# A change to a kernel

A Trainium2 kernel in raw Bass. Each change is traced through the code before it is run; then its result is given, and at the end why.

## The inputs

From the reference program:

~~~python
kernel_name = 'mk_flamingo_gated_d2_seqx_r4_8d3de0'
~~~

The reference program's inputs, by name, type and shape:

~~~text
x: float32 [16, 256, 256]
ctx_1024: float32 [16, 256, 256]
g_xattn: float32 [2]
g_ffn: float32 [2]
L0_xattn_Wq: float32 [256, 256]
L0_xattn_Wk: float32 [256, 256]
L0_xattn_Wv: float32 [256, 256]
L0_ffn_gate_w: float32 [32, 256]
L0_ffn_e_bias: float32 [32]
L0_ffn_up_w: float32 [32, 128, 256]
L0_ffn_down_w: float32 [32, 256, 128]
L0_ffn_shared_up_w: float32 [512, 256]
L0_ffn_shared_down_w: float32 [256, 512]
L1_xattn_wq: float32 [256, 256]
L1_xattn_bq: float32 [256]
L1_xattn_wk: float32 [256, 256]
L1_xattn_bk: float32 [256]
L1_xattn_wv: float32 [256, 256]
L1_xattn_bv: float32 [256]
L1_xattn_wo: float32 [256, 256]
L1_xattn_bo: float32 [256]
L1_ffn_W_fc: float32 [1024, 256]
L1_ffn_W_proj: float32 [256, 1024]
~~~

## The kernel

This version passes the check below. Parts that the changes do not touch are left out, as marked.

~~~python
from contextlib import ExitStack
import numpy as np
import concourse.bass as bass
from concourse import mybir
F32 = mybir.dt.float32
F16 = mybir.dt.float16
ALU = mybir.AluOpType
ACT = mybir.ActivationFunctionType
AX_X = mybir.AxisListType.X
P = 128
NB, SEQ, D = 16, 256, 256
DT = D // P
PAIR = 2
T = PAIR * SEQ
TT = T // P
GROUPS = NB // PAIR
EXPERTS, SHARED = 32, 4
CHUNKS = EXPERTS + SHARED
FC = 8
TOP_GROUPS, TOP_K = 4, 6
EXPERT_GROUPS = 8
ROUTED_SCALE = 2.5
HEADS, HD = 16, 16
STEPS, BETA, THRESHOLD = 5, 0.9, 1.0
EPS = 1e-5
SX = 16.0
SW = 256.0
SR = 8.0
SV = 16.0
SM = 16.0
SF = 1.0 / 16.0
BIG = 1.0e30
WEIGHTS = {}
def pack(part, sizes):
    at = 0
    for name, n in sizes:
        WEIGHTS[name] = (part, at, n)
        at += n
    return at
STAGES = 3
_cols = (pack(0, (("wq0", DT * D), ("wk0", DT * D), ("wv0", DT * D), ("gate", DT * EXPERTS),
# ... lines 42 to 44 left out
ROUNDS = (7, 2)
STAGE = tuple(-(-c // (r * STAGES)) for c, r in zip(_cols, ROUNDS))
WCOLS = tuple(n * r * STAGES for n, r in zip(STAGE, ROUNDS))
CONSTS = {}
CCOLS = 0
# ... lines 50 to 53 left out
HEAD = 4
class Signal:
    def __init__(self, sem, events):
        self.sem = sem
        self.events = list(events)
    def at(self, g, event):
        return HEAD + g * len(self.events) + self.events.index(event) + 1
def wait(eng, sem, value):
    if not isinstance(value, int) or value > 0:
        eng.wait_ge(sem, value)
class Banks:
    def __init__(self, banks, full, read, steps):
        self.banks, self.full, self.read, self.steps = banks, full, read, list(steps)
    def bank(self, step):
        return self.banks[self.steps.index(step) % len(self.banks)]
    def reader(self, step):
        return self.read[self.steps.index(step) % len(self.banks)]
    def full_at(self, g, step):
        return g * len(self.steps) + self.steps.index(step) + 1
    def read_at(self, g, step, done=1):
        k, n = self.steps.index(step), len(self.banks)
        return HEAD + g * len(range(k % n, len(self.steps), n)) + k // n + done
    def wait_free(self, eng, g, step):
        wait(eng, self.reader(step), self.read_at(g, step, 0))
    def wait_full(self, eng, g, step):
        eng.wait_ge(self.full, self.full_at(g, step))
    def wait_read(self, eng, g, step):
        eng.wait_ge(self.reader(step), self.read_at(g, step))
def constants():
    c = np.zeros((P, CCOLS), np.float32)
    def put(name, a):
        o, n = CONSTS[name]
        c[:a.shape[0], o:o + n] = a.reshape(a.shape[0], n)
# ... lines 87 to 101 left out
    den = np.zeros((P, P))
    den[32 * (np.arange(P) // 32) + HD, np.arange(P)] = 1
    put("den", den)
    pick = np.zeros((P, EXPERTS))
    pick[np.arange(64), np.arange(64) % 32] = 1
    put("pick", pick)
    return c
def build(nc, x, ctx, gates, weights0, weights1, consts, ebias, bqk, bv, bo, x_mid, den_mid, out):
    with ExitStack() as whole:
        sem = lambda name: whole.enter_context(nc.semaphore(name))
        psum = [whole.enter_context(nc.psum_tensor(f"bank{b}", [P, 512], F32)) for b in range(8)]
        def sb(name, shape, dt=F32, to=whole):
            return to.enter_context(nc.sbuf_tensor(name, shape, dt))
# ... lines 115 to 125 left out
        def const(name):
            o, n = CONSTS[name]
            return table[:, o:o + n]
        ident = const("ident")
        layer0 = whole.enter_context(ExitStack())
        w0_hi, w0_lo = (sb(f"w0_{n}", [P, WCOLS[0]], F16, layer0) for n in ("hi", "lo"))
        w_hi, w_lo = (w0_hi, w1_hi), (w0_lo, w1_lo)
        def weight(part, name, start, n):
            layer, at, _ = WEIGHTS[name]
            return part[layer][:, at + start:at + start + n]
        loaded = [sem(f"weights_loaded{i}") for i in range(STAGES)]
        consts_in = sem("consts_in")
# ... lines 138 to 141 left out
        with ExitStack() as first:
# ... lines 143 to 146 left out
            def _(sp):
                for t, src in ((table[:, :], consts), (bias_qk[:, :], bqk),
                               (bias_e[:, :], ebias.partition_broadcast(P)),
                               (bias_v[:, :], bv.partition_broadcast(P)),
                               (bias_o[:, :], bo.partition_broadcast(P)),
                               (gate_in[:, :], gates.partition_broadcast(P))):
                    sp.dma_start(t, src).then_inc(consts_in, 16)
                for s in range(STAGES):
                    sp.dma_start(stage[:, s, 0:STAGE[0]], weights0[:, s * STAGE[0]:(s + 1) * STAGE[0]]) \
                      .then_inc(loaded[s], 16)
                for k, src, before, rounds in packs:
                    n = STAGE[k]
                    with sp.Fori(1 if k == 0 else 0, rounds) as i:
                        for s in range(STAGES):
                            sp.wait_ge(split, (i + before) * STAGES + s - STAGES + 1)
                            sp.dma_start(stage[:, s, 0:n], src[:, bass.ds(i * (STAGES * n) + s * n, n)]) \
                              .then_inc(loaded[s], 16)
            @block.scalar
            def _(act):
                act.wait_ge(consts_in, 6 * 16)
                nc.scalar.activation(tanh_g[:, :], gate_in[:, :], ACT.Tanh).then_inc(tanh_done, 1)
                for k, _, before, rounds in packs:
                    n = STAGE[k]
                    with act.Fori(0, rounds) as i:
                        for s in range(STAGES):
                            act.wait_ge(loaded[s], (i + before) * 16 + 16)
                            nc.scalar.activation(w_hi[k][:, bass.ds(i * (STAGES * n) + s * n, n)], stage[:, s, 0:n],
                                                 ACT.Copy, scale=SW).then_inc(rounded, 1)
            @block.vector
            def _(dve):
                nc.vector.memset(minus_half[:, :], -0.5).then_inc(setup_done, 1)
                dve.wait_ge(consts_in, 6 * 16)
                nc.vector.tensor_copy(pick16[:, :], const("pick")).then_inc(setup_done, 1)
                dve.wait_ge(tanh_done, 1)
                for k, undo in enumerate((1 / SV, 1 / SW, 1.0, 1 / STEPS)):
                    nc.vector.tensor_scalar(step_of[:, k:k + 1], tanh_g[:, k:k + 1], undo, None, ALU.mult) \
                      .then_inc(setup_done, 1)
                for k, _, before, rounds in packs:
                    n = STAGE[k]
                    with dve.Fori(0, rounds) as i:
                        for s in range(STAGES):
                            dve.wait_ge(rounded, (i + before) * STAGES + s + 1)
                            cols = bass.ds(i * (STAGES * n) + s * n, n)
                            nc.vector.scalar_tensor_tensor(out=w_lo[k][:, cols], in0=stage[:, s, 0:n], scalar=SW,
                                                           in1=w_hi[k][:, cols], op0=ALU.mult, op1=ALU.subtract) \
                              .then_inc(split, 1)
        def parts3(a_hi, a_lo, b_hi, b_lo):
            return ((a_hi, b_hi), (a_hi, b_lo), (a_lo, b_hi))
        def product(pe, dst, pairs):
            todo = [ab for a_hi, a_lo, b_hi, b_lo in pairs for ab in parts3(a_hi, a_lo, b_hi, b_lo)]
            for n, (a, b) in enumerate(todo):
                mm = pe.matmul(dst, a, b, start=n == 0, stop=n == len(todo) - 1)
            return mm
        def run(main, *sides):
            never = 1000
            slots = [next(side, never) for side in sides]
            def until(now):
                for n, side in enumerate(sides):
                    while slots[n] <= now:
                        slots[n] = next(side, never)
            for now, _ in enumerate(main):
                until(now)
            until(never - 1)
        def transposes(pe, bank, src, dt):
            for tt in range(TT):
                mm = pe.transpose(bank[:, tt * P:(tt + 1) * P], src[:, tt, dt * P:(dt + 1) * P], ident)
            return mm
        with ExitStack() as first:
            x_tok = [sb(f"x_tok{p}", [P, TT, D], to=first) for p in range(2)]
# ... lines 216 to 254 left out
            FILL = {"ctx0": 0, "ctx1": 0, "k0": 2, "k1": 3, "v0": 4, "v1": 5, "x0": 7, "x1": 7, "q0": 9, "q1": 10,
# ... lines 256 to 267 left out
            combined = Signal(sem("a_combined"), [0])
            preset = sem("a_preset")
            waited = sem("a_waited")
            up_done = Signal(sem("a_up_done"), range(CHUNKS))
# ... lines 272 to 279 left out
            def previous(sig, g, k):
                return HEAD + g * len(sig.events) + k + 1
            block = first.enter_context(nc.Block())
            def attend_sp(sp, i, j):
                p = j
                wait(sp, x_out[p], 16 * i)
                sp.dma_start(x_tok[p][:, :, :], x[2 * i + j]).then_inc(x_in[p], 16)
                g = 2 * i + j
                if not isinstance(g, int) or g > 0:
                    ring.wait_full(sp, g - 1, "ctx1")
                sp.dma_start(ctx_tok[:, :, :], ctx[2 * i + j]).then_inc(ctx_in, 16)
            def attend_pe(pe, i, j):
                p, g = j, 2 * i + j
                def fill(step):
                    ring.wait_free(pe, g, step)
                    return ring.bank(step)
                def project(s, a_hi, a_lo, src):
                    for m in range(2):
                        yield FILL[f"{s}{m}"]
                        b = fill(f"{s}{m}")
                        for dt in range(DT):
                            ring.wait_read(pe, g, f"{src}{dt}")
                        product(pe, b[:, :], [(weight(w_hi, f"w{s}0", dt * D + m * P, P),
                                               weight(w_lo, f"w{s}0", dt * D + m * P, P),
                                               a_hi[:, dt, :], a_lo[:, dt, :]) for dt in range(DT)]) \
                            .then_inc(ring.full, 1)
# ... lines 306 to 374 left out
                def high(step, hi, scale):
                    yield FILL[step]
                    ring.wait_full(act, g, step)
                    nc.scalar.activation(hi, ring.bank(step)[:, :], ACT.Copy, scale=scale).then_inc(hi_done.sem, 1)
                def high_turned(s):
                    act.wait_ge(turned.sem, turned.at(g, s))
                    nc.scalar.activation(rot_hi[s][:, :, :], rot[s][:, 0:2, :], ACT.Copy).then_inc(hi_done.sem, 1)
# ... lines 382 to 405 left out
            def moments_of(dve, sig, src):
                for tt in range(TT):
                    nc.vector.bn_stats(stats[:, tt, :], src[:, tt, :])
                dve.drain()
                for tt in range(TT):
                    nc.vector.bn_aggr(moments[:, tt, :], stats[:, tt, :])
                dve.drain()
                nc.vector.tensor_scalar(var_eps[:, :], moments[:, :, 1], EPS, None, ALU.add).then_inc(sig.sem, 1)
            def normalise(dve, sig, k, rs, g, src):
                dve.wait_ge(rs.sem, rs.at(g, f"{k}"))
                for tt in range(TT):
                    ins = nc.vector.tensor_scalar(xn[:, tt, :], src[:, tt, :], moments[:, tt, 0:1], rstd[:, tt:tt + 1],
                                                  ALU.subtract, ALU.mult)
                ins.then_inc(sig.sem, 1)
            def low_of_bank(dve, rg, sig, g, step, key, hi, lo, scale, cols=slice(None), rows=slice(None)):
                dve.wait_ge(sig.sem, sig.at(g, key))
                nc.vector.scalar_tensor_tensor(out=lo, in0=rg.bank(step)[rows, cols], scalar=scale, in1=hi,
                                               op0=ALU.mult, op1=ALU.subtract).then_inc(rg.reader(step), 1)
            def attend_dve(dve, i, j):
                p, g = j, 2 * i + j
                def low(step, hi, lo, scale):
                    yield FILL[step]
                    low_of_bank(dve, ring, hi_done, g, step, step, hi, lo, scale)
                def turn(s):
                    cos = const(f"c{s}").unsqueeze(1).to_broadcast([P, PAIR, SEQ])
                    sin = const(f"s{s}").unsqueeze(1).to_broadcast([P, PAIR, SEQ])
                    for m, (fa, fb) in enumerate(((cos, sin), (sin, cos))):
                        yield FILL[f"{s}{m}"]
                        ring.wait_full(dve, g, f"{s}{m}")
                        src = ring.bank(f"{s}{m}")[:, :].rearrange("p (b t) -> p b t", b=PAIR)
                        for n, f in enumerate((fa, fb)):
                            ins = nc.vector.tensor_tensor(
                                rot[s][:, 2 * m + n, :].rearrange("p (b t) -> p b t", b=PAIR), src, f, ALU.mult)
                        ins.then_inc(ring.reader(f"{s}{m}"), 1)
                def values(n):
                    yield from low(f"v{n}", v_hi[:, 2 * n:2 * n + 2, :].rearrange("p t d -> p (t d)"),
                                   v_lo[:, 2 * n:2 * n + 2, :].rearrange("p t d -> p (t d)"), SV / (SX * SW))
# ... lines 443 to 491 left out
            def low_of_turned(dve, g, s):
                dve.wait_ge(hi_done.sem, hi_done.at(g, s))
                nc.vector.tensor_tensor(rot_lo[s][:, :, :], rot[s][:, 0:2, :], rot_hi[s][:, :, :], ALU.subtract) \
                  .then_inc(lo_done.sem, 1)
            def router(dve, g):
                V = nc.vector
                def done(ins):
                    dve.drain()
                yield
# ... lines 501 to 516 left out
                for tt in range(TT):
                    ins = V.max(top8[:, tt, :], g_pad[:, tt, :])
                done(ins)
                for tt in range(TT):
                    ins = V.match_replace(g_out[:, tt, :], top8[:, tt, :], g_pad[:, tt, :], -BIG)
                done(ins)
                yield
                done(V.tensor_scalar(g_mask[:, :, :], g_out[:, :, 0:EXPERT_GROUPS], -BIG, None, ALU.is_equal))
                for tt in range(TT):
                    ins = V.tensor_tensor(e_pad[:, tt, 0:EXPERTS].rearrange("p (g f) -> p g f", f=4),
                                          biased[:, tt, :].rearrange("p (g f) -> p g f", f=4),
                                          g_mask[:, tt, :].unsqueeze(2).to_broadcast([P, EXPERT_GROUPS, 4]), ALU.mult)
                done(ins)
                yield
                for tt in range(TT):
                    ins = V.max(top8[:, tt, :], e_pad[:, tt, :])
                done(ins)
                for tt in range(TT):
                    ins = V.match_replace(e_out[:, tt, :], top8[:, tt, :], e_pad[:, tt, :], -BIG)
                done(ins)
                yield
                done(V.scalar_tensor_tensor(out=chosen[:, :, :], in0=e_out[:, :, 0:EXPERTS], scalar=-BIG,
# ... lines 539 to 545 left out
            def attend_pool(pool, i, j):
                g = 2 * i + j
                def power(k):
                    pool.wait_ge(norm.sem, norm.at(g, f"var{k}"))
                    nc.gpsimd.tensor_tensor(rstd[:, :], var_eps[:, :], minus_half[:, :], ALU.pow) \
                      .then_inc(rsqrt.sem, 1)
                def turn(s):
                    for m in range(2):
                        ring.wait_read(pool, g, f"{s}{m}")
                    nc.gpsimd.tensor_tensor(rot[s][:, 0, :], rot[s][:, 0, :], rot[s][:, 2, :], ALU.subtract)
                    nc.gpsimd.tensor_tensor(rot[s][:, 1, :], rot[s][:, 1, :], rot[s][:, 3, :], ALU.add) \
                      .then_inc(turned.sem, 1)
                yield FILL["k1"] + 1
# ... lines 559 to 567 left out
                def up(e):
                    wait(pe, relu_done.sem, previous(relu_done, g, e - 2))
                    product(pe, hbank[e % 2][:, :],
                            [(weight(w_hi, "up", (e * DT + dt) * P, P), weight(w_lo, "up", (e * DT + dt) * P, P),
                              xf_hi[p][:, dt, :], xf_lo[p][:, dt, :]) for dt in range(DT)]).then_inc(up_done.sem, 1)
                def spread(e):
                    wait(pe, gated_done.sem, previous(gated_done, g, e - 1))
                    pe.matmul(cbank[:, :], pick16[0:96, e:e + 1].to_broadcast([96, P]), comb_t[p][:, :],
                              start=True, stop=True).then_inc(cb_done.sem, 1)
# ... lines 577 to 634 left out
            def experts_pool(pool, i, j):
                g = 2 * i + j
                for e in range(CHUNKS):
                    if e < EXPERTS:
                        pool.wait_ge(gated_done.sem, gated_done.at(g, e))
                    else:
                        pool.wait_ge(relu_done.sem, relu_done.at(g, e))
                    wait(pool, hid_lo_done.sem, previous(hid_lo_done, g, e - 3))
                    by = gated if e < EXPERTS else relu
                    nc.gpsimd.tensor_tensor(hid[:, e % 3, :], relu[:, e % 2, :], by[:, e % 2, :], ALU.mult) \
                      .then_inc(hid_done.sem, 1)
                    yield
            def experts_sp(sp, i, j):
                g = 2 * i + j
                sp.wait_ge(x_done.sem, x_done.at(g, 1))
                sp.dma_start(x_mid[g], x_tok[j][:, :, :]).then_inc(x_out[j], 16)
            def both(eng, attend, experts):
                for _ in attend(eng, 0, 0):
                    pass
                with eng.Fori(0, GROUPS // 2 - 1) as i:
                    for j in range(2):
                        run(experts(eng, i, j), attend(eng, i + j, 1 - j))
                last = GROUPS // 2 - 1
                run(experts(eng, last, 0), attend(eng, last, 1))
                run(experts(eng, last, 1), iter(()))
            @block.sync
            def _(sp):
                attend_sp(sp, 0, 0)
                attend_sp(sp, 0, 1)
                with sp.Fori(0, GROUPS // 2 - 1) as i:
                    for j in range(2):
                        experts_sp(sp, i, j)
                        attend_sp(sp, i + 1, j)
                for j in range(2):
                    experts_sp(sp, GROUPS // 2 - 1, j)
                for j in range(2):
                    sp.wait_ge(x_out[j], 16 * (GROUPS // 2))
            @block.tensor
            def _(pe):
                pe.wait_ge(preset, 1)
                both(pe, attend_pe, experts_pe)
            @block.scalar
            def _(act):
                both(act, attend_act, experts_act)
            @block.vector
            def _(dve):
                for p in range(2):
                    nc.vector.memset(comb_t[p][64:96, :], 0.0)
                nc.vector.memset(g_pad[:, :, EXPERT_GROUPS:], BIG)
                nc.vector.memset(e_pad[:, :, EXPERTS:], BIG).then_inc(preset, 1)
                dve.wait_ge(preset, 1)
                both(dve, attend_dve, experts_dve)
            @block.gpsimd
            def _(pool):
                for s in (norm, rsqrt, hi_done, lo_done, turned, combined, up_done, relu_done, cb_done, gated_done,
                          hid_done, hid_hi_done, hid_lo_done, down_done, x_done):
                    pool.sem_inc(s.sem, HEAD)
                for s in ring.read:
                    pool.sem_inc(s, HEAD)
                both(pool, attend_pool, experts_pool)
        layer0.close()
        with ExitStack() as second:
# ... lines 697 to 707 left out
            qk_hi, qk_lo = ([sb(f"qk_{n}{p}", [P, 4, T], F16, second) for p in range(2)] for n in ("hi", "lo"))
            v_one = [sb(f"v_one{p}", [P, TT, HEADS, 2 * HD], to=second) for p in range(2)]
            q_stack, k_stack = ([sb(f"{n}_stack{b}", [P, HEADS, SEQ], F16, second) for b in range(PAIR)] for n in "qk")
            row_max = sb("row_max", [P, 2, HEADS], to=second)
            max_hi, max_lo = (sb(f"max_{n}", [HEADS, SEQ], F16, second) for n in ("hi", "lo"))
            NPR = 4
# ... lines 714 to 721 left out
            xf_hi, xf_lo = (sb(f"xf1_{n}", [P, DT, T], F16, second) for n in ("hi", "lo"))
            relu = sb("relu1", [P, 2, T], to=second)
            hid = sb("hid1", [P, 2, T], to=second)
            hid_hi, hid_lo = (sb(f"hid1_{n}", [P, 2, T], F16, second) for n in ("hi", "lo"))
            drive, leak, spike, spikes = (sb(n, [P, TT * D], to=second) for n in ("drive", "leak", "spike", "spikes"))
            mem = [sb(f"mem{k}", [P, TT * D], to=second) for k in range(2)]
            acc, ubank = psum[0:2], psum[2]
            heads = range(HEADS)
            ROW = HEADS + 4
            SLOTS = PAIR * ROW
            MAX = tuple(b * ROW for b in range(PAIR))
            TURN = tuple(b * ROW + HEADS for b in range(PAIR))
            MIX_LAG = 2
            firsts = Banks(psum[3:5], sem("b_first_full"), [sem(f"b_first_read{b}") for b in range(2)],
                           [s for b in range(PAIR) for s in (*(f"{b}max{h}" for h in heads), f"{b}turn")])
            seconds = Banks(psum[5:6], sem("b_second_full"), [sem("b_second_read")],
                            [f"{b}exp{h}" for b in range(PAIR) for h in heads])
            FRONT = {s: 2 + 2 * n for n, s in enumerate(("ctx0", "ctx1", "k0", "k1", "x0", "x1", "q0", "q1", "v0", "v1"))}
            front = Banks(psum[6:7], sem("b_front_full"), [sem("b_front_read")], list(FRONT))
            MIXED = tuple((b + 2) * ROW for b in range(PAIR))
            DIVIDE = (MIXED[0] + 5, MIXED[1] + 6)
            WO = (DIVIDE[1] - 1, DIVIDE[1] + 3)
            NORM, F_AT, UP_AT, UP_STEP, DOWN_LAG = WO[1] + 2, WO[1] + 5, WO[1] + 8, 4, 6
            DRIVE_AT = UP_AT + UP_STEP * (FC - 1) + DOWN_LAG + 1
            FIRE_STEP = 3
            def fire_slot(k, c):
                return DRIVE_AT + 1 + FIRE_STEP * (2 * (k - 2) + c) // 2
            FIRED_AT = DRIVE_AT + 1 + FIRE_STEP * STEPS
            tail = Banks(psum[7:8], sem("b_tail_full"), [sem("b_tail_read")],
                         ["wo0", "wo1", "f0", "f1"] + [f"up{f}" for f in range(FC)])
            TAIL_TURNS = FIRED_AT // SLOTS
            x_in, ctx_in, res_in, x_out = (sem(f"b_{n}") for n in ("x_in", "ctx_in", "res_in", "x_out"))
            norm = Signal(sem("b_norm"), ["var0", "xn0"])
            norm_f = Signal(sem("b_norm_f"), ["var0", "xn0"])
            rsqrt, rsqrt_f = Signal(sem("b_rsqrt"), ["0"]), Signal(sem("b_rsqrt_f"), ["0"])
            front_hi = Signal(sem("b_front_hi"), ["ctx0", "ctx1", "k0", "k1", "x0", "x1", "q0", "q1"])
            front_lo = Signal(sem("b_front_lo"), ["k0", "k1", "q0", "q1"])
            values = Signal(sem("b_values"), range(TT))
            stacked = [sem(f"b_stacked{b}") for b in range(PAIR)]
            STACKED = 6 * 16
            max_high = Signal(sem("b_max_high"), ["0max", "1max"])
            max_stacked = sem("b_max_stacked")
            mixing = Signal(sem("b_mixing"), [f"{b}head{h}" for b in range(PAIR) for h in heads])
            mix_read = Signal(sem("b_mix_read"), [f"{b}{n}" for b in range(PAIR) for n in range(2)])
            den_in, den_saved, inverse_in = sem("b_den_in"), sem("b_den_saved"), sem("b_inverse_in")
            inverted = Signal(sem("b_inverted"), range(PAIR))
            att_done = Signal(sem("b_att_done"), range(PAIR))
            att_high = Signal(sem("b_att_high"), range(PAIR))
            att_low = Signal(sem("b_att_low"), range(PAIR))
            x_mixed = Signal(sem("b_x_mixed"), range(PAIR))
            tail_hi = Signal(sem("b_tail_hi"), ["f0", "f1"])
            hid_done = Signal(sem("b_hid_done"), range(FC))
            hid_hi_done = Signal(sem("b_hid_hi_done"), range(FC))
            hid_lo_done = Signal(sem("b_hid_lo_done"), range(FC))
            down_done = Signal(sem("b_down_done"), range(FC))
            driven = Signal(sem("b_driven"), range(2))
            potential = Signal(sem("b_potential"), [(k, c) for k in range(2, STEPS + 1) for c in range(2)])
            over = Signal(sem("b_over"), [(k, c) for k in range(2, STEPS + 1) for c in range(2)])
            counted = Signal(sem("b_counted"), [(k, c) for k in range(1, STEPS + 1) for c in range(2)])
            fired = Signal(sem("b_fired"), [0])
            preset = sem("b_preset")
            passed, pool_passed = sem("b_passed"), sem("b_pool_passed")
            heads_start = (norm, norm_f, rsqrt, rsqrt_f, front_hi, front_lo, values, max_high, mixing, mix_read,
# ... lines 785 to 787 left out
            def exists(g, first=0):
                return not isinstance(g, int) or first <= g < GROUPS
            def groups(eng, front_of, attention_of, tail_of):
                def beside(g, p):
                    sides = [tail_of(eng, g - turn, (p + turn) % 2, turn)
                             for turn in range(TAIL_TURNS, 0, -1) if exists(g - turn)]
                    if exists(g + 1):
                        sides.append(front_of(eng, g + 1, 1 - p))
                    run(attention_of(eng, g, p), *sides)
                run(iter(()), front_of(eng, 0, 0))
                for g in range(TAIL_TURNS):
                    beside(g, g % 2)
                with eng.Fori(0, (GROUPS - 1 - TAIL_TURNS) // 2) as i:
                    for k in range(TAIL_TURNS, TAIL_TURNS + 2):
                        beside(i * 2 + k, k % 2)
                for g in range(GROUPS - 1, GROUPS + TAIL_TURNS):
                    beside(g, g % 2)
            def in_turn(turn, steps):
                for slot, work, *args in sorted(steps, key=lambda s: s[0]):
                    if slot // SLOTS == turn:
                        yield slot % SLOTS
                        work(*args)
            def load(sp, g):
                sp.dma_start(ctx_tok[:, :, :], ctx[g]).then_inc(ctx_in, 16)
                sp.dma_start(x_tok[:, :, :], x_mid[g]).then_inc(x_in, 16)
            def stack(sp, g, p, b):
                for stack, first_tile, roles in ((k_stack, 0, (qk_hi, qk_hi, qk_lo)), (q_stack, 2, (qk_hi, qk_lo, qk_hi))):
                    for r, part in enumerate(roles):
                        sp.dma_start(stack[b][r * HD:(r + 1) * HD, :, :],
                                     part[p][:, first_tile:first_tile + 2, b * SEQ:(b + 1) * SEQ]).then_inc(stacked[b], 16)
            def stack_max(sp, g, b):
                firsts.wait_read(sp, g, f"{b}turn")
                sp.dma_start(q_stack[b][96:97, :, :], max_hi[:, :]).then_inc(max_stacked, 16)
                sp.dma_start(q_stack[b][97:98, :, :], max_lo[:, :]).then_inc(max_stacked, 16)
            def invert(sp, g, b):
                n = g * PAIR + b + 1
                sp.wait_ge(mix_read.sem, mix_read.at(g, f"{b}1"))
                sp.dma_start(den[:, :], mixed[HD:HD + 97:32, :, :]).then_inc(den_in, 16)
                sp.wait_ge(inverted.sem, inverted.at(g, b))
                sp.dma_start(den_mid[b].rearrange("c (r k) -> (c r) k", k=den.shape[1]), den_inv[:, :]).then_inc(den_saved, 16)
                sp.wait_ge(den_saved, 16 * n)
                for c in range(4):
                    sp.dma_start(inverse[32 * c:32 * c + 32, :, :].rearrange("p n q -> p (n q)"),
                                 den_mid[b, c].partition_broadcast(32)).then_inc(inverse_in, 16)
            @block.sync
            def _(sp):
                sp.wait_ge(preset, 1)
                load(sp, 0)
                def stacks(g, p, b):
                    sp.wait_ge(front_lo.sem, front_lo.at(g, "q1"))
                    if exists(g - 1):
                        sp.sem_inc(passed, 1)
                        seconds.wait_full(sp, g - 1, f"{b}exp{HEADS - 1}")
                    stack(sp, g, p, b)
                def beside(g, p):
                    if exists(g - 1):
                        stack_max(sp, g - 1, 0)
                    if exists(g - 2):
                        wait(sp, x_out, HEAD + 16 * (g - 3))
                        sp.dma_start(x_res[p][:, :, :], x_mid[g - 2]).then_inc(res_in, 16)
                    if exists(g + 1):
                        sp.wait_ge(norm.sem, norm.at(g, "xn0"))
                        sp.sem_inc(passed, 1)
                        front.wait_full(sp, g, "ctx1")
                        load(sp, g + 1)
                    if exists(g - 2):
                        invert(sp, g - 2, 1)
                    if exists(g):
                        stacks(g, p, 0)
                    if exists(g - 1):
                        stack_max(sp, g - 1, 1)
                        invert(sp, g - 1, 0)
                    if exists(g):
                        stacks(g, p, 1)
                    if exists(g - 3):
                        sp.wait_ge(fired.sem, fired.at(g - 3, 0))
                        sp.dma_start(out[g - 3], x_res[1 - p][:, :, :]).then_inc(x_out, 16)
                for g in range(TAIL_TURNS):
                    beside(g, g % 2)
                with sp.Fori(0, (GROUPS - 1 - TAIL_TURNS) // 2) as i:
                    for k in range(TAIL_TURNS, TAIL_TURNS + 2):
                        beside(i * 2 + k, k % 2)
                for g in range(GROUPS - 1, GROUPS + 3):
                    beside(g, g % 2)
                sp.wait_ge(x_out, HEAD + 16 * GROUPS)
            def front_pe(pe, g, p):
                def fill(step):
                    front.wait_free(pe, g, step)
                    return front.bank(step)
                for dt in range(DT):
                    yield FRONT[f"ctx{dt}"]
# ... lines 879 to 881 left out
                def project(s, a_hi, a_lo, src):
                    for m in range(2):
                        yield FRONT[f"{s}{m}"]
                        b = fill(f"{s}{m}")
                        front.wait_read(pe, g, f"{src}1")
                        product(pe, b[:, :], [(weight(w_hi, f"w{s}1", dt * D + m * P, P),
                                               weight(w_lo, f"w{s}1", dt * D + m * P, P),
                                               a_hi[:, dt, :], a_lo[:, dt, :]) for dt in range(DT)]) \
                            .then_inc(front.full, 1)
# ... lines 891 to 906 left out
            def attention_pe(pe, g, p):
                def maxima(b, h):
                    if h == 0:
                        pe.wait_ge(stacked[b], (g + 1) * STACKED)
                    firsts.wait_free(pe, g, f"{b}max{h}")
                    bank = firsts.bank(f"{b}max{h}")
                    for qt in range(2):
                        mm = pe.matmul(bank[:, qt * SEQ:(qt + 1) * SEQ], q_stack[b][0:96, h, qt * P:(qt + 1) * P],
                                       k_stack[b][0:96, h, :], start=True, stop=True)
                    mm.then_inc(firsts.full, 1)
                def turn(b):
                    for h in (HEADS - 2, HEADS - 1):
                        firsts.wait_read(pe, g, f"{b}max{h}")
                    bank = firsts.bank(f"{b}turn")
                    for qt in range(2):
                        mm = pe.transpose(bank[0:HEADS, qt * P:(qt + 1) * P], row_max[:, qt, :], ident)
                    mm.then_inc(firsts.full, 1)
                def scores(g, b, h):
                    if h == 0:
                        pe.wait_ge(max_stacked, (g * PAIR + b + 1) * 32)
                    seconds.wait_free(pe, g, f"{b}exp{h}")
                    bank = seconds.bank(f"{b}exp{h}")
                    for kt in range(2):
                        mm = pe.matmul(bank[:, kt * SEQ:(kt + 1) * SEQ], k_stack[b][0:98, h, kt * P:(kt + 1) * P],
                                       q_stack[b][0:98, h, :], start=True, stop=True)
                    mm.then_inc(seconds.full, 1)
                def mix(g, p, b, h):
# ... lines 934 to 956 left out
            def project_out(pe, g, b):
                tail.wait_free(pe, g, f"wo{b}")
                pe.wait_ge(att_low.sem, att_low.at(g, b))
                for qt in range(2):
                    mm = product(pe, tail.bank(f"wo{b}")[:, qt * D:(qt + 1) * D],
                                 [(att_hi[:, n, qt * P:(qt + 1) * P], att_lo[:, n, qt * P:(qt + 1) * P],
                                   weight(w_hi, "wo", n * D, D), weight(w_lo, "wo", n * D, D)) for n in range(4)])
                mm.then_inc(tail.full, 1)
            def tail_pe(pe, g, p, turn):
                def turn_f(dt):
                    if dt == 0:
                        pe.wait_ge(norm_f.sem, norm_f.at(g, "xn0"))
                    tail.wait_free(pe, g, f"f{dt}")
                    transposes(pe, tail.bank(f"f{dt}"), xn, dt).then_inc(tail.full, 1)
                def up(f):
                    tail.wait_free(pe, g, f"up{f}")
                    product(pe, tail.bank(f"up{f}")[:, :],
                            [(weight(w_hi, "fc", (f * DT + dt) * P, P), weight(w_lo, "fc", (f * DT + dt) * P, P),
                              xf_hi[:, dt, :], xf_lo[:, dt, :]) for dt in range(DT)]).then_inc(tail.full, 1)
                def down(f):
                    if f == 0:
                        pe.wait_ge(driven.sem, driven.at(g, 1) - 2)
                    pe.wait_ge(hid_lo_done.sem, hid_lo_done.at(g, f))
                    for tt in range(TT):
                        hi, lo = (h[:, f % 2, tt * P:(tt + 1) * P] for h in (hid_hi, hid_lo))
                        for n, (a, b) in enumerate(parts3(hi, lo, weight(w_hi, "proj", f * D, D),
                                                          weight(w_lo, "proj", f * D, D))):
                            mm = pe.matmul(acc[tt // 2][:, (tt % 2) * D:(tt % 2 + 1) * D], a, b,
                                           start=f == 0 and n == 0 and tt % 2 == 0,
                                           stop=f == FC - 1 and n == 2, skip_group_check=True)
                    mm.then_inc(down_done.sem, 1)
                yield from in_turn(turn, [(WO[b], project_out, pe, g, b) for b in range(PAIR)]
                                   + [(F_AT + 2 * dt, turn_f, dt) for dt in range(DT)]
                                   + [(UP_AT + UP_STEP * f, up, f) for f in range(FC)]
                                   + [(UP_AT + UP_STEP * f + DOWN_LAG, down, f) for f in range(FC)])
            @block.tensor
            def _(pe):
                pe.wait_ge(preset, 1)
                groups(pe, front_pe, attention_pe, tail_pe)
            def front_act(act, g, p):
                def high(step, hi):
                    yield FRONT[step]
                    front.wait_full(act, g, step)
                    nc.scalar.activation(hi, front.bank(step)[:, :], ACT.Copy, scale=SX).then_inc(front_hi.sem, 1)
                def biased(first, s, n):
                    for m in range(2):
                        yield FRONT[f"{s}{m}"]
                        front.wait_full(act, g, f"{s}{m}")
                        nc.scalar.activation(qk[:, m, :], front.bank(f"{s}{m}")[:, :], ACT.Identity,
                                             bias=bias_qk[:, n + m:n + m + 1], scale=1 / (SX * SW)) \
                          .then_inc(front.reader(f"{s}{m}"), 1)
                        front.wait_read(act, g, f"{s}{m}")
                        if s == "k":
                            for st in stacked:
                                wait(act, st, (g - 1) * STACKED)
                        nc.scalar.activation(qk_hi[p][:, first + m, :], qk[:, m, :], ACT.Copy).then_inc(front_hi.sem, 1)
                for dt in range(DT):
                    yield from high(f"ctx{dt}", ct_hi[:, dt, :])
                yield from biased(0, "k", 2)
                for dt in range(DT):
                    yield from high(f"x{dt}", xt_hi[:, dt, :])
                yield from biased(2, "q", 0)
            def attention_act(act, g, p):
                def evacuate(g, b, n):
                    act.wait_ge(mixing.sem, mixing.at(g, f"{b}head{8 * n + 7}"))
                    act.wait_ge(att_done.sem, att_done.at(g, b) - 1)
                    nc.scalar.activation(mixed[:, n, :], ubank[:, :], ACT.Copy).then_inc(mix_read.sem, 1)
                for s in range(SLOTS):
                    b, h = divmod(s, ROW)
                    gb, bb = (g, 0) if b == 1 else (g - 1, 1)
                    if exists(gb):
# ... lines 1028 to 1030 left out
                        if h in heads:
                            seconds.wait_full(act, gb, f"{bb}exp{h}")
                            act.wait_ge(mixing.sem, mixing.at(gb, f"{bb}head{h}") - NPR)
                            nc.scalar.activation(prob[:, h % NPR, :, :], seconds.bank(f"{bb}exp{h}")[:, :],
                                                 ACT.Exp, scale=float(HD) ** -0.5) \
                              .then_inc(seconds.reader(f"{bb}exp{h}"), 1)
                    if exists(g) and h == HEADS:
# ... lines 1038 to 1042 left out
            def tail_act(act, g, p, turn):
                def high_att(b):
                    act.wait_ge(att_done.sem, att_done.at(g, b))
                    nc.scalar.activation(att_hi[:, :, :], att[:, :, :], ACT.Copy).then_inc(att_high.sem, 1)
                def high_f(dt):
                    tail.wait_full(act, g, f"f{dt}")
                    nc.scalar.activation(xf_hi[:, dt, :], tail.bank(f"f{dt}")[:, :], ACT.Copy, scale=SX) \
                      .then_inc(tail_hi.sem, 1)
                def rectify(f):
                    tail.wait_full(act, g, f"up{f}")
                    act.wait_ge(hid_done.sem, hid_done.at(g, f) - 2)
                    nc.scalar.activation(relu[:, f % 2, :], tail.bank(f"up{f}")[:, :], ACT.Relu,
                                         scale=SF ** 0.5 / (SX * SW)).then_inc(tail.reader(f"up{f}"), 1)
                def high(f):
                    act.wait_ge(hid_done.sem, hid_done.at(g, f))
                    act.wait_ge(down_done.sem, down_done.at(g, f) - 2)
                    nc.scalar.activation(hid_hi[:, f % 2, :], hid[:, f % 2, :], ACT.Copy).then_inc(hid_hi_done.sem, 1)
                def drive_out():
                    act.wait_ge(down_done.sem, down_done.at(g, FC - 1))
                    act.wait_ge(fired.sem, fired.at(g, 0) - 1)
                    for n in range(2):
                        nc.scalar.activation(drive[:, n * 2 * D:(n + 1) * 2 * D], acc[n][:, :], ACT.Copy,
                                             scale=1 / (SW * SF)).then_inc(driven.sem, 1)
                def square(f):
                    tail.wait_read(act, g, f"up{f}")
                    act.wait_ge(hid_lo_done.sem, hid_lo_done.at(g, f) - 2)
                    nc.scalar.activation(hid[:, f % 2, :], relu[:, f % 2, :], ACT.Square).then_inc(hid_done.sem, 1)
                yield from in_turn(turn, [(DIVIDE[b], high_att, b) for b in range(PAIR)]
# ... lines 1071 to 1073 left out
                                   + [(UP_AT + UP_STEP * f + 2, high, f) for f in range(FC)]
                                   + [(DRIVE_AT, drive_out)])
            @block.scalar
            def _(act):
                groups(act, front_act, attention_act, tail_act)
            V = nc.vector
            def front_dve(dve, g, p):
                def low(step, hi, lo):
                    yield FRONT[step] + 1
                    low_of_bank(dve, front, front_hi, g, step, step, hi, lo, SX)
                def low_qk(first, s):
                    for m in range(2):
                        yield FRONT[f"{s}{m}"] + 1
                        dve.wait_ge(front_hi.sem, front_hi.at(g, f"{s}{m}"))
                        V.tensor_tensor(qk_lo[p][:, first + m, :], qk[:, m, :], qk_hi[p][:, first + m, :], ALU.subtract) \
                         .then_inc(front_lo.sem, 1)
# ... lines 1090 to 1100 left out
                for n in range(2):
# ... lines 1102 to 1105 left out
                    for half in range(2):
                        ins = V.scalar_tensor_tensor(
                            out=v_one[p][:, 2 * n + half, :, 0:HD],
                            in0=front.bank(f"v{n}")[:, half * D:(half + 1) * D].rearrange("p (h d) -> p h d", h=HEADS),
                            scalar=1 / (SX * SW), in1=bias_v[:, :].rearrange("p (h d) -> p h d", h=HEADS),
# ... lines 1111 to 1113 left out
            def attention_dve(dve, g, p):
                for s in range(SLOTS):
                    b, h = divmod(s, ROW)
                    if exists(g) and h in heads:
                        firsts.wait_full(dve, g, f"{b}max{h}")
                        V.tensor_reduce(row_max[:, :, h], firsts.bank(f"{b}max{h}")[:, :].rearrange("p (q k) -> p q k", q=2),
                                        AX_X, ALU.max).then_inc(firsts.reader(f"{b}max{h}"), 1)
                    if exists(g) and h == HEADS:
                        low_of_bank(dve, firsts, max_high, g, f"{b}turn", f"{b}max", max_hi[:, :], max_lo[:, :],
                                    -1 / SM, cols=slice(0, SEQ), rows=slice(0, HEADS))
                    yield
            def tail_dve(dve, g, p, turn):
                xs = x_res[p][:, :, :].rearrange("p t d -> p (t d)")
                def invert(b):
                    dve.wait_ge(den_in, 16 * (g * PAIR + b + 1))
                    V.reciprocal(den_inv[:, :], den[:, :]).then_inc(inverted.sem, 1)
                def divide(b):
                    dve.wait_ge(inverse_in, 64 * (g * PAIR + b + 1))
                    dve.wait_ge(att_low.sem, att_low.at(g, b) - 1)
                    V.tensor_tensor(att[:, :, :], mixed[:, :, :], inverse[:, :, :], ALU.mult).then_inc(att_done.sem, 1)
                def low_att(b):
                    dve.wait_ge(att_high.sem, att_high.at(g, b))
                    V.tensor_tensor(att_lo[:, :, :].rearrange("p n q -> p (n q)"), att[:, :, :].rearrange("p n q -> p (n q)"),
                                    att_hi[:, :, :].rearrange("p n q -> p (n q)"), ALU.subtract).then_inc(att_low.sem, 1)
# ... lines 1138 to 1148 left out
                def moments_f():
                    dve.wait_ge(x_mixed.sem, x_mixed.at(g, 1))
                    moments_of(dve, norm_f, x_res[p])
                def low_f(dt):
                    low_of_bank(dve, tail, tail_hi, g, f"f{dt}", f"f{dt}", xf_hi[:, dt, :], xf_lo[:, dt, :], SX)
                def low_hid(f):
                    dve.wait_ge(hid_hi_done.sem, hid_hi_done.at(g, f))
                    V.tensor_tensor(hid_lo[:, f % 2, :], hid[:, f % 2, :], hid_hi[:, f % 2, :], ALU.subtract) \
                     .then_inc(hid_lo_done.sem, 1)
# ... lines 1158 to 1161 left out
                        dve.wait_ge(potential.sem, potential.at(g, (k - 1, c)))
                    cols = slice(c * 2 * D, (c + 1) * 2 * D)
                    before = drive if k == 2 else mem[(k - 1) % 2]
                    V.scalar_tensor_tensor(out=leak[:, cols], in0=before[:, cols], scalar=BETA, in1=drive[:, cols],
                                           op0=ALU.mult, op1=ALU.add)
                    dve.drain()
                    if k > 3:
                        dve.wait_ge(counted.sem, counted.at(g, (k - 2, c)))
                    V.scalar_tensor_tensor(out=mem[k % 2][:, cols], in0=before[:, cols], scalar=THRESHOLD,
                                           in1=leak[:, cols], op0=ALU.is_gt, op1=ALU.subtract, reverse1=True) \
                     .then_inc(potential.sem, 1)
                def add_spikes():
                    dve.wait_ge(counted.sem, counted.at(g, (STEPS, 1)))
                    V.scalar_tensor_tensor(out=xs, in0=spikes[:, :], scalar=step_of[:, 3:4], in1=xs,
                                           op0=ALU.mult, op1=ALU.add).then_inc(fired.sem, 1)
                yield from in_turn(turn, [(WO[b] + 1, add_attention, b) for b in range(PAIR)]
                                   + [(MIXED[b] + b, invert, b) for b in range(PAIR)]
                                   + [(DIVIDE[b], divide, b) for b in range(PAIR)]
                                   + [(DIVIDE[b] + 1, low_att, b) for b in range(PAIR)]
                                   + [(NORM, moments_f), (NORM + 1, normalise, dve, norm_f, 0, rsqrt_f, g, x_res[p])]
                                   + [(F_AT + 2 * dt + 1, low_f, dt) for dt in range(DT)]
                                   + [(UP_AT + UP_STEP * f + 3, low_hid, f) for f in range(FC)]
                                   + [(fire_slot(k, c), integrate, k, c) for k in range(2, STEPS + 1) for c in range(2)]
                                   + [(FIRED_AT, add_spikes)])
            @block.vector
            def _(dve):
                for t in (*q_stack, *k_stack):
                    V.memset(t[:, :, :].bitcast(F32), 0.0)
                dve.drain()
                for t in k_stack:
                    V.memset(t[96:98, :, :], SM)
                for t in v_one:
                    ins = V.memset(t[:, :, :, :], 1.0)
                ins.then_inc(preset, 1)
                groups(dve, front_dve, attention_dve, tail_dve)
            def power(pool, sig, rs, g):
                pool.wait_ge(sig.sem, sig.at(g, "var0"))
                nc.gpsimd.tensor_tensor(rstd[:, :], var_eps[:, :], minus_half[:, :], ALU.pow).then_inc(rs.sem, 1)
            def front_pool(pool, g, p):
                yield FRONT["k0"]
                power(pool, norm, rsqrt, g)
            def tail_pool(pool, g, p, turn):
                def count(k, c):
                    cols = slice(c * 2 * D, (c + 1) * 2 * D)
                    if k == 1:
                        pool.wait_ge(driven.sem, driven.at(g, c))
                        pool.sem_inc(pool_passed, 1)
                        pool.wait_ge(fired.sem, fired.at(g, 0) - 1)
                        pool.sem_inc(pool_passed, 1)
                        nc.gpsimd.tensor_scalar(spikes[:, cols], drive[:, cols], THRESHOLD, None, ALU.is_gt) \
                          .then_inc(counted.sem, 1)
                    else:
                        pool.wait_ge(counted.sem, counted.at(g, (k - 1, c)))
                        pool.sem_inc(pool_passed, 1)
                        pool.wait_ge(potential.sem, potential.at(g, (k, c)))
                        pool.sem_inc(pool_passed, 1)
                        nc.gpsimd.tensor_scalar(spike[:, cols], mem[k % 2][:, cols], THRESHOLD, None, ALU.is_gt) \
                          .then_inc(over.sem, 1)
                        pool.wait_ge(over.sem, over.at(g, (k, c)))
                        nc.gpsimd.tensor_tensor(spikes[:, cols], spikes[:, cols], spike[:, cols], ALU.add) \
                          .then_inc(counted.sem, 1)
                yield from in_turn(turn, [(NORM, power, pool, norm_f, rsqrt_f, g)]
                                   + [(DRIVE_AT + 1, count, 1, c) for c in range(2)]
                                   + [(fire_slot(k, c), count, k, c) for k in range(2, STEPS + 1) for c in range(2)])
            @block.gpsimd
            def _(pool):
                for s in heads_start:
                    pool.sem_inc(s.sem, HEAD)
                for s in (*firsts.read, *seconds.read, *front.read, *tail.read, x_out):
                    pool.sem_inc(s, HEAD)
                groups(pool, front_pool, lambda pool, g, p: iter(range(SLOTS)), tail_pool)
def kernel(**inputs):
    import concourse.bacc as _bacc
    from concourse.bass_utils import run_bass_kernel_spmd as _run
    a = {k: np.asarray(v) for k, v in inputs.items()}
    def tokens(v):
        return np.ascontiguousarray(v.reshape(GROUPS, TT, P, D).transpose(0, 2, 1, 3))
    def rows(w, cols=None):
        w = w if cols is None else w[:, cols]
        return w.reshape(DT, P, -1).transpose(1, 0, 2).reshape(P, -1)
    def up(w):
        return w.reshape(-1, P, DT, P).transpose(3, 0, 2, 1).reshape(P, -1)
    def down(w):
        return w.reshape(D, -1, P).transpose(2, 1, 0).reshape(P, -1)
    halves = np.concatenate([np.arange(0, D, 2), np.arange(1, D, 2)])
    by_place = np.arange(D).reshape(HEADS // 2, 2, HD).transpose(1, 2, 0).reshape(D)
    wo = a["L1_xattn_wo"].reshape(4, 4, HD, D).transpose(1, 2, 0, 3)
    wo_rows = np.zeros((4, 2 * HD, 4, D), np.float32)
    wo_rows[:, :HD] = wo
    packed = (
        [rows(a["L0_xattn_Wq"], halves), rows(a["L0_xattn_Wk"], halves), rows(a["L0_xattn_Wv"]),
         rows(a["L0_ffn_gate_w"].T),
         up(np.concatenate([a["L0_ffn_up_w"].reshape(EXPERTS * P, D), a["L0_ffn_shared_up_w"]])),
         a["L0_ffn_down_w"].transpose(2, 0, 1).reshape(P, -1), down(a["L0_ffn_shared_down_w"])],
        [rows(a["L1_xattn_wq"], by_place), rows(a["L1_xattn_wk"], by_place), rows(a["L1_xattn_wv"]),
         wo_rows.reshape(P, 4 * D), up(a["L1_ffn_W_fc"]), down(a["L1_ffn_W_proj"])],
    )
    for ws, n in zip(packed, WCOLS):
        ws.append(np.zeros((P, n - sum(w.shape[1] for w in ws)), np.float32))
    bqk = np.stack([a[n][by_place].reshape(2, P) for n in ("L1_xattn_bq", "L1_xattn_bk")]).reshape(4, P).T
    arrays = {
        "x": tokens(a["x"]), "ctx": tokens(a["ctx_1024"]),
        "gates": np.stack([a["g_xattn"], a["g_ffn"]], axis=1).reshape(4),
        "weights0": np.concatenate(packed[0], axis=1), "weights1": np.concatenate(packed[1], axis=1),
        "consts": constants(),
        "ebias": a["L0_ffn_e_bias"], "bqk": bqk, "bv": a["L1_xattn_bv"], "bo": a["L1_xattn_bo"],
    }
    arrays = {f"in_{k}": np.ascontiguousarray(v) for k, v in arrays.items()}
    nc = _bacc.Bacc("TRN2", target_bir_lowering=False, num_devices=1)
    aps = [nc.dram_tensor(k, v.shape, F32, kind="ExternalInput").ap() for k, v in arrays.items()]
    x_mid = nc.dram_tensor("x_mid", (GROUPS, P, TT, D), F32, kind="Internal").ap()
    out = nc.dram_tensor("out_x", (GROUPS, P, TT, D), F32, kind="ExternalOutput").ap()
    den_mid = nc.dram_tensor("den_mid", (PAIR, 4, 4 * SEQ), F32, kind="Internal").ap()
    build(nc, *aps, x_mid, den_mid, out)
    r = _run(nc, [arrays], core_ids=[0])
    got = r.results[0]["out_x"]
    return got.reshape(GROUPS, P, TT, D).transpose(0, 2, 1, 3).reshape(NB, SEQ, D)
~~~

## The check

Each version is built for the chip and then run in the instruction-level simulator with its race detector on. The run must end, and the outputs must be finite and agree with the reference within bounds. A version can fail by a data race, a semaphore race, a deadlock, NaN or inf, wrong values, a read of memory that it has not written, or a refusal by the build. The simulator fills memory that was never written with NaN and refuses most reads of bytes that still belong to an earlier tile.

## Change 1, to the kernel above

~~~diff
--- before.py
+++ after.py
@@ -745,8 +745,8 @@
             DRIVE_AT = UP_AT + UP_STEP * (FC - 1) + DOWN_LAG + 1
             FIRE_STEP = 3
             def fire_slot(k, c):
-                return DRIVE_AT + 1 + FIRE_STEP * (2 * (k - 2) + c) // 2
-            FIRED_AT = DRIVE_AT + 1 + FIRE_STEP * STEPS
+                return DRIVE_AT + 4 + FIRE_STEP * (2 * (k - 2) + c) // 2
+            FIRED_AT = fire_slot(STEPS, 1) + 2
             tail = Banks(psum[7:8], sem("b_tail_full"), [sem("b_tail_read")],
                          ["wo0", "wo1", "f0", "f1"] + [f"up{f}" for f in range(FC)])
             TAIL_TURNS = FIRED_AT // SLOTS
@@ -831,7 +831,6 @@
                                  den_mid[b, c].partition_broadcast(32)).then_inc(inverse_in, 16)
             @block.sync
             def _(sp):
-                sp.wait_ge(preset, 1)
                 load(sp, 0)
                 def stacks(g, p, b):
                     sp.wait_ge(front_lo.sem, front_lo.at(g, "q1"))
@@ -991,7 +990,7 @@
                                    + [(UP_AT + UP_STEP * f + DOWN_LAG, down, f) for f in range(FC)])
             @block.tensor
             def _(pe):
-                pe.wait_ge(preset, 1)
+                pe.wait_ge(preset, 1 + PAIR)
                 groups(pe, front_pe, attention_pe, tail_pe)
             def front_act(act, g, p):
                 def high(step, hi):
@@ -1185,13 +1184,13 @@
                                    + [(FIRED_AT, add_spikes)])
             @block.vector
             def _(dve):
-                for t in (*q_stack, *k_stack):
-                    V.memset(t[:, :, :].bitcast(F32), 0.0)
+                for t in k_stack:
+                    V.memset(t[96:P, :, :].bitcast(F32), 0.0)
                 dve.drain()
                 for t in k_stack:
                     V.memset(t[96:98, :, :], SM)
                 for t in v_one:
-                    ins = V.memset(t[:, :, :, :], 1.0)
+                    ins = V.memset(t[:, :, :, HD:], 1.0)
                 ins.then_inc(preset, 1)
                 groups(dve, front_dve, attention_dve, tail_dve)
             def power(pool, sig, rs, g):
@@ -1229,6 +1228,8 @@
                     pool.sem_inc(s.sem, HEAD)
                 for s in (*firsts.read, *seconds.read, *front.read, *tail.read, x_out):
                     pool.sem_inc(s, HEAD)
+                for t in q_stack:
+                    nc.gpsimd.memset(t[96:P, :, :].bitcast(F32), 0.0).then_inc(preset, 1)
                 groups(pool, front_pool, lambda pool, g, p: iter(range(SLOTS)), tail_pool)
 def kernel(**inputs):
     import concourse.bacc as _bacc
~~~

### Trace

1. Hunks in order.
- Slots: `fire_slot` moves from `DRIVE_AT + 1` to `DRIVE_AT + 4`. `FIRED_AT` becomes `fire_slot(STEPS, 1) + 2`. Both place `integrate`, `count` and `add_spikes`, and feed `TAIL_TURNS`.
- SP: the wait `preset >= 1` before `load(sp, 0)` is removed.
- PE: waits `preset >= 1 + PAIR`, that is 3.
- DVE: the memset of all 128 partitions of `q_stack` and `k_stack` becomes a memset of `k_stack[96:P]` only. The ones in `v_one` now cover columns `HD:` only.
- Pool: two memsets of `q_stack[b][96:P]`, each adding 1 to `preset`, after the HEAD increments.

2. Slot arithmetic. ROW = 20 and SLOTS = 40, so MIXED = (40, 60), DIVIDE = (45, 66), WO = (65, 69). NORM = 71, F_AT = 74, UP_AT = 77, DRIVE_AT = 77 + 28 + 6 + 1 = 112. Old `fire_slot` ran from 113 to 113 + 21 // 2 = 123, with FIRED_AT = 113 + 15 = 128. New `fire_slot` runs from 116 to 116 + 10 = 126, with FIRED_AT = 128. TAIL_TURNS = 128 // 40 = 3 both times, so SP's hard-coded g - 3 stays in agreement.

3. Could the moved slots create a cycle? `drive_out` is at 112, `count(1, c)` at 113, and the pairs (k, c) at 116, 117, 119, 120, 122, 123, 125, 126. Pool and DVE use the same `fire_slot`, and `count` k = 1 comes ahead of all of them. The crossing at slot 120 puts (3, 1) first in turn 3. Its wait on potential (2, 1) is for slot 117, in the preceding turn. `add_spikes` sits at slot 8 of turn 3. The next group's `drive_out`, at slot 32 of that same pass, waits for `fired.at(g, 0) - 1`, which slot 8 supplies. The order holds. Part of `integrate` is left out.

4. Does PE's wait still get met? DVE's last `v_one` memset adds 1, and Pool's two memsets add 2, for a total of 3. Pool reaches its memsets with no wait ahead of them, and DVE has none before its own increment. The wait passes once, with all three increments needed, so no subset can meet it.

5. New operands. `t[96:P, :, :].bitcast(F32)` starts at partition 96 and covers 32 partitions with 16 * 256 F16 values, or 8192 bytes, viewed as 2048 F32 values. It is SBUF, which GpSimd may write. No space changes.

6. SP without its wait. `load(sp, 0)` writes `ctx_tok` and `x_tok`, which the preset memsets do not name. Next is `stacks(0, 0, 0)`, behind `front_lo.at(g, "q1")`. That signal needs PE's front work, which comes after `preset >= 3`. `load(sp, 1)` waits for `front` ctx1, likewise PE work.

7. Rows 96 and 97 of `q_stack`: Pool zeroes them and `stack_max` later writes them by DMA. `stack_max` waits `firsts.wait_read(..., "0turn")`, whose bank was filled by PE after `preset >= 3`, hence after both Pool memsets completed. On `k_stack`, `V.memset(t[96:98], SM)` follows a `dve.drain()`. Ordered.

8. `v_one` columns 0:HD: who writes them? `front_dve` writes `v_one[p][:, 2 * n + half, :, 0:HD]` with n in 0..1 and half in 0..1, giving token tiles 0, 1, 2, 3 = TT. All first-HD columns are thus covered for each p, and columns HD to 2*HD keep 1.0. The lines of `mix` that read it are left out; `values` is a signal over range(TT).

9. Which rows of the stacks are written now? Question: do the DMAs cover partitions 0 to 95, as the reduced memset supposes?
`stack` loops `for r, part in enumerate(roles)` with three roles, writing `stack[b][r * HD:(r + 1) * HD, :, :]`. HD = 16, so
- r = 0: rows 0..15
- r = 1: rows 16..31
- r = 2: rows 32..47.
The shape check agrees: the source is 128 * 2 * 256 = 65536 elements and the destination is 16 * 16 * 256 = 65536. The semaphore count agrees too: two stacks times three roles is six DMAs, and `STACKED = 6 * 16`. So 48 rows are written per stack.

10. Does another printed writer reach rows 48..95? `stack_max` writes rows 96:97 and 97:98 of `q_stack`. DVE writes `k_stack` 96:P and 96:98. Pool writes `q_stack` 96:P. The removed `V.memset(t[:, :, :].bitcast(F32), 0.0)` over both stacks was the writer of 48..95. The other visible uses of these names are PE reads. The declaration lines near the stacks are partly left out, but the printed initialising block holds all visible memsets.

11. Who reads those rows? `maxima(b, h)` multiplies `q_stack[b][0:96, h, ...]` with `k_stack[b][0:96, h, :]`, a contraction over 96 partitions. For g = 0, b = 0, h = 0 it waits `stacked[0] >= 96`, which the six DMAs meet, then reads rows 48..95 of both operands. The later `scores` reads 0:98 and has the same gap. Each product sums 48 rows of real parts and 48 rows never written in this phase. Zero on neither side is guaranteed, so nothing cancels them.

12. What lies there? The stacks are allocated after `layer0.close()` and the first stack's exit, so the bytes are either never written (NaN fill) or those of a freed first-phase tensor such as `w0_hi`. Addresses cannot be formed from the printed lines. Either case is a read of memory that this version has not written under that name. If stale bytes were merely let through, NaN or wrong scores would follow downstream.

13. Weighing. The slot move, the preset count, the removed SP wait, the `v_one` narrowing and the Pool memsets all close. The uncovered partitions 48..95 of both stacks are reached on every schedule, at the first `maxima` matmul of group 0, ahead of any output. The forecast is a failure by an unwritten read there, with NaN as the nearest alternative name for it.

Verdict before the run: it reads memory that it has not written, or goes out of bounds (chance of passing: 3 in 100).

### Result

The version read memory that it had not written, or went out of bounds.

~~~text
RuntimeError: Attempt to read data for sbuf tensor q_stack0 (id: 90) accessed memory that's potentially conflicting with
  - w0_lo (line 114, 
~~~

## Trying a fix

Steps 9 to 12 found this fault: `q_stack0`, id 90 in the message, is read while bytes still belong to freed `w0_lo`, and the cut message's 114 is its line. A repair must clear partitions 48 to 95 of both stacks before `maxima`; the two narrowed memsets are the place.

~~~diff
--- before.py
+++ after.py
@@ -1186,5 +1186,5 @@
             def _(dve):
                 for t in k_stack:
-                    V.memset(t[96:P, :, :].bitcast(F32), 0.0)
+                    V.memset(t[:, :, :].bitcast(F32), 0.0)
                 dve.drain()
                 for t in k_stack:
@@ -1230,5 +1230,5 @@
                     pool.sem_inc(s, HEAD)
                 for t in q_stack:
-                    nc.gpsimd.memset(t[96:P, :, :].bitcast(F32), 0.0).then_inc(preset, 1)
+                    nc.gpsimd.memset(t[:, :, :].bitcast(F32), 0.0).then_inc(preset, 1)
                 groups(pool, front_pool, lambda pool, g, p: iter(range(SLOTS)), tail_pool)
 def kernel(**inputs):
~~~

Both stacks are zeroed whole, DVE taking `k_stack` and Pool `q_stack`. The count of 3 and all allocations stay. Rows 0 to 47 are now written twice, but the stacking DMAs follow `front_lo`, which depends on PE past `preset >= 3`, so both memsets come first. The left-out front lines could still hide an ordering fault with the moved firing slots or the missing SP wait; that risk looks small. Chance of passing: 88 in 100.

The patched version passed the check.

The run confirms that zeroing both stacks whole ends the unwritten read; the patched version was not run on a chip. The patch cures the fault: the operands themselves change, and no order is added. It gives up the narrowing of the stack memsets, and keeps their split between DVE and Pool. The slot move, the removed SP wait and the `v_one` narrowing passed only together, so none is proven alone. The try calls 114 the line of `w0_lo`, but line 114 is the `return` in `sb`, the helper that allocates it; `w0_lo` is declared further down.

## Why change 1 failed

The deciding rule is the stated check: most reads of bytes that still belong to an earlier tensor are refused, the read of `q_stack0` here among them. A matmul reads every partition that its operands name, so rows 48 to 95, where no later DMA lands, must be written in both operands. For right scores it is enough that one operand holds zeros there and the other finite values, so the try's demand to clear both stacks is stricter than needed. Before the change, the memset of `t[:, :, :]` over both stacks supplied them. The instruction stopped is likely the first `maxima` matmul of group 0.

A chip would be harmed (not run). It would add 48 stale products to every score, in `maxima` and again in `scores`, since both operands lack the zeros.

The trace in hindsight. The forecast was right, and steps 9 to 11 decided it. Step 12 left open whether the bytes were never written or a freed tensor's, and gave `w0_hi` as an example; the printed part of the message names `w0_lo` for `q_stack0`, and says nothing of `k_stack`.

Step 6 has SP's order wrong: it says "Next is `stacks(0, 0, 0)`". In `beside(0, 0)` the wait on `norm.at(g, "xn0")`, the wait for `ctx1` and `load(sp, g + 1)` come first. Its conclusion stands, since `front_lo` still holds `stacks` back.

Steps 3 and 8 rest partly on left-out lines of `integrate`, `front_dve` and `mix`. The patched version keeps the slot move, the `v_one` narrowing and PE's wait for 3, which supports their closures without testing each alone.

To carry over. When a start-up memset is narrowed, count the bytes that other writes really reach before each read (here the DMAs' partitions, roles times HD) and compare them with the whole range that every reader of that tensor names.
